# A change to a kernel

A Trainium2 kernel in raw Bass. Each change is traced through the code before it is run; then its result is given, and at the end why.

## The inputs

From the reference program:

~~~python
kernel_name = 'mk_adaln_d2_jaxref_r8_a68f01'
~~~

The reference program's inputs, by name, type and shape:

~~~text
L0_attn_embedded: float32 [1, 2048, 128]
L0_attn_Wq: float32 [128, 128]
L0_attn_bq: float32 [128]
L0_attn_Wk: float32 [128, 128]
L0_attn_bk: float32 [128]
L0_attn_Wv: float32 [128, 128]
L0_attn_bv: float32 [128]
L0_attn_gamma: float32 [128]
L0_attn_beta: float32 [128]
L0_ffn_ln1_w: float32 [128]
L0_ffn_ln2_w: float32 [128]
L0_ffn_wqkv: float32 [192, 128]
L0_ffn_wo: float32 [128, 128]
L0_ffn_gate_w: float32 [8, 128]
L0_ffn_w13: float32 [8, 512, 128]
L0_ffn_w2: float32 [8, 128, 256]
L0_c: float32 [1, 128]
L0_wmod: float32 [128, 768]
L1_attn_qw: float32 [128, 128]
L1_attn_kw: float32 [128, 128]
L1_attn_vw: float32 [128, 128]
L1_attn_ow: float32 [128, 128]
L1_ffn_wqkv: float32 [2, 128, 1536]
L1_ffn_q_scale: float32 [2, 64]
L1_ffn_k_scale: float32 [2, 64]
L1_ffn_wo: float32 [2, 512, 128]
L1_ffn_ln_g: float32 [2, 128]
L1_ffn_ln_b: float32 [2, 128]
L1_ffn_w1: float32 [2, 128, 682]
L1_ffn_b1: float32 [2, 682]
L1_ffn_w2: float32 [2, 341, 128]
L1_ffn_b2: float32 [2, 128]
L1_c: float32 [1, 128]
L1_wmod: float32 [128, 768]
~~~

## The kernel

This version passes the check below. Parts that the changes do not touch are left out, as marked.

~~~python
from contextlib import ExitStack
import concourse.bass as bass
from concourse import mybir
F32 = mybir.dt.float32
BF16 = mybir.dt.bfloat16
F32R = mybir.dt.float32r
I32 = mybir.dt.int32
ACT = mybir.ActivationFunctionType
ALU = mybir.AluOpType
AX = mybir.AxisListType
P = 128
S = 2048
NT = S // P
BANK = 512
NC = S // BANK
NH = 16
HD = P // NH
# ... lines 18 to 26 stand in the diff
NPROBS = 3
VW = HD + 1
PART = S * NH // P
NE, FF = 8, 256
LH, LD = 8, 64
INNER = LH * LD
NPAIR = LH // 2
WINDOW = 64
KEYS = P + WINDOW
HID = int(P * 4 * 2 / 3)
LN_EPS = 1e-5
NEG = -1e30
def chunk(c):
    return slice(c * BANK, (c + 1) * BANK)
def bank(psum, n, wide=1):
    return psum[:, n * BANK:(n + wide) * BANK]
def load_inputs(nc, psum, x, x_T, ident, loads):
    with ExitStack() as ctx:
        x_tok = ctx.enter_context(nc.sbuf_tensor("x_tok", [P, NT, P], F32))
        turned = [bank(psum, c) for c in range(NC)]
        x_in = ctx.enter_context(nc.semaphore("x_in"))
        loaded = ctx.enter_context(nc.semaphore("loaded"))
        turned_full = ctx.enter_context(nc.semaphore("turned_full"))
        x_done = ctx.enter_context(nc.semaphore("x_done"))
        block = ctx.enter_context(nc.Block())
        here, there = loads[0::2], loads[1::2]
        @block.sync
        def _(sp):
            sp.dma_start(x_tok[:, :, :], x[0].rearrange("(t p) f -> p t f", p=P)).then_inc(x_in, 16)
            sp.dma_start(ident[0], ident[1]).then_inc(x_in, 16)
            for to, source in here:
                sp.dma_start(to, source).then_inc(loaded, 16)
            sp.wait_ge(loaded, 16 * len(loads))
        @block.scalar
        def _(act):
            for to, source in there:
                act.dma_start(to, source).then_inc(loaded, 16)
        @block.tensor
        def _(pe):
            pe.wait_ge(x_in, 32)
            for t in range(NT):
                m = nc.tensor.transpose(turned[t // 4][:, t % 4 * P:(t % 4 + 1) * P], x_tok[:, t, :], ident[0])
                if t % 4 == 3:
                    m.then_inc(turned_full, 1)
        @block.vector
        def _(dve):
            for c in range(NC):
                dve.wait_ge(turned_full, c + 1)
                nc.vector.tensor_copy(x_T[:, chunk(c)], turned[c][:, :]).then_inc(x_done, 1)
def store_output(nc, psum, x_T, out, ident):
    with ExitStack() as ctx:
        x_tok = ctx.enter_context(nc.sbuf_tensor("out_tok", [P, NT, P], F32))
        turned = [bank(psum, c) for c in range(NC)]
        turned_full = ctx.enter_context(nc.semaphore("out_turned_full"))
        tok_done = ctx.enter_context(nc.semaphore("tok_done"))
        stored = ctx.enter_context(nc.semaphore("stored"))
        block = ctx.enter_context(nc.Block())
        @block.tensor
        def _(pe):
            for t in range(NT):
                m = nc.tensor.transpose(turned[t // 4][:, t % 4 * P:(t % 4 + 1) * P], x_T[:, t * P:(t + 1) * P], ident)
                if t % 4 == 3:
                    m.then_inc(turned_full, 1)
        @block.vector
        def _(dve):
            for c in range(NC):
                dve.wait_ge(turned_full, c + 1)
                nc.vector.tensor_copy(x_tok[:, 4 * c:4 * c + 4, :], turned[c][:, :].rearrange("p (t f) -> p t f", f=P)).then_inc(tok_done, 1)
        @block.sync
        def _(sp):
            for c in range(NC):
                sp.wait_ge(tok_done, c + 1)
                sp.dma_start(out[0, c * BANK:(c + 1) * BANK, :].rearrange("(t p) f -> p t f", p=P),
                             x_tok[:, 4 * c:4 * c + 4, :]).then_inc(stored, 16)
            sp.wait_ge(stored, 16 * NC)
def modulation(nc, psum, layers, mod, gamma, beta, gated):
    NL = len(layers)
    with ExitStack() as ctx:
        c_silu = ctx.enter_context(nc.sbuf_tensor("c_silu", [P, NL], F32))
        sign = ctx.enter_context(nc.sbuf_tensor("gate_sign", [P, NL, 2], F32))
# ... lines 107 to 138 left out
def norm(nc, psum, name, src_T, out_T, averages, eps, scale, shift=None, add_to=None):
    centred = shift is not None
    centring, mean_rows, first_rows = averages[:, 0:P], averages[:, P:P + 32], averages[:, 2 * P:3 * P]
    with ExitStack() as ctx:
        sb = lambda n, s: ctx.enter_context(nc.sbuf_tensor(f"{name}_{n}", s, F32))
# ... lines 144 to 148 left out
        sem = lambda n: ctx.enter_context(nc.semaphore(f"{name}_{n}"))
# ... lines 150 to 160 left out
        def _(pe):
# ... lines 162 to 169 left out
            for c in range(NC):
                rows = slice(32 * c, 32 * c + 32)
# ... lines 172 to 203 left out
def project(nc, psum, name, h_T, wq, wk, wv, q_dram, k_dram, v_aug, bias=None, rope=None):
    NB = 3
    with ExitStack() as ctx:
        raw = [[bank(psum, 2 * b + n) for n in range(2)] for b in range(2)]
        v_ps = [bank(psum, 4 + b) for b in range(2)]
        sb = lambda n: ctx.enter_context(nc.sbuf_tensor(f"{name}_{n}", [P, NB, BANK], F32))
        full, turn = sb("full"), sb("turn")
        piece = ctx.enter_context(nc.sbuf_tensor(f"{name}_piece", [P, NB, 2, BANK], F32))
        sem = lambda n: ctx.enter_context(nc.semaphore(f"{name}_{n}"))
# ... lines 213 to 293 left out
        sem = lambda n: ctx.enter_context(nc.semaphore(f"{name}_{n}"))
# ... lines 295 to 320 left out
                pe.wait_ge(regroup_done, NC)
                for h in range(NH):
                    last = nc.tensor.transpose(front[h // 4][:, h % 4 * P:(h % 4 + 1) * P], regrouped[:, h, :], ident)
                    if h % 4 == 3:
                        last.then_inc(out_full, 1)
        @block.vector
        def _(dve):
            nc.vector.reciprocal(inv[:, :], den).then_inc(inv_done, 1)
            for c in range(NC):
                dve.wait_ge(den_full, c + 1)
                nc.vector.tensor_tensor(z_T[:, chunk(c)], z_T[:, chunk(c)], front[c], ALU.mult).then_inc(z_done, 1)
            if wo is None:
                for n in range(NC):
                    dve.wait_ge(turned_full, n + 1)
                    nc.vector.tensor_copy(regrouped[:, :, :].rearrange("r h (g d) -> r g h d", d=HD)[:, 4 * n:4 * n + 4],
                                          back[n].rearrange("r (g h d) -> r g h d", g=4, d=HD)).then_inc(regroup_done, 1)
            for c in range(NC):
                dve.wait_ge(out_full, c + 1)
                if wo is not None:
                    nc.vector.scalar_tensor_tensor(x_T[:, chunk(c)], back[c], gate, x_T[:, chunk(c)], ALU.mult, ALU.add)
                else:
                    nc.vector.tensor_tensor(z_T[:, chunk(c)], x_T[:, chunk(c)], front[c], ALU.add)
class Plan:
    def __init__(self, causal):
        self.causal = causal
        if causal:
            self.units = [(g, c) for g in range(NG) for c in (range(NC) if g % 2 == 0 else reversed(range(NC)))]
        else:
            self.units = [(g, c) for g in range(NG) for c in range(NC)]
        self.blocks = [4 * (c + 1) if causal else NT for g, c in self.units]
        self.steps = [(u, kb) for u in range(len(self.units)) for kb in range(self.blocks[u])]
        self.first_step = [sum(self.blocks[:u]) for u in range(len(self.units) + 1)]
        tiles = [[(u, qt, pr, kc, i) for qt in range(4) for pr in range(2) for kc in range(c + 1 if causal else NC) for i in range(2)]
                 for u, (g, c) in enumerate(self.units)]
        self.stream = []
        self.turn_at = []
        self.done_at = []
        for u, mine in enumerate(tiles):
            for n, tile in enumerate(mine):
                if u > 0 and n == BEHIND:
                    self.turn_at.append(len(self.stream))
                    self.stream.append((u - 1,))
                self.stream.append(tile)
            self.done_at.append(len(self.stream))
        self.turn_at.append(len(self.stream))
        self.stream.append((len(tiles) - 1,))
        self.begun_at = [next(e for e, item in enumerate(self.stream) if item[0] == u and len(item) > 1) for u in range(len(tiles))]
    def issued_by(self, u, share):
        at = [min(len(self.stream), t + 1 + SPARE) for t in self.turn_at] + [len(self.stream)]
        return at[u] + round((at[u + 1] - at[u]) * share)
    def width(self, qt, c, kc):
        return (qt + 1) * P if self.causal and kc == c else BANK
    def from_column(self, u, kb):
        return max(0, kb - 4 * self.units[u][1]) * P if self.causal else 0
    def on_diagonal(self, u, kb):
        return kb // 4 == self.units[u][1]
def attention(nc, psum, name, causal, scale, q_dram, k_dram, v_aug, z_dram, z_T, den, ident, mask=None):
    plan = Plan(causal)
    units, steps, stream = plan.units, plan.steps, plan.stream
    NU, NS = len(units), len(steps)
    with ExitStack() as ctx:
        sb = lambda n, s, d=F32: ctx.enter_context(nc.sbuf_tensor(f"{name}_{n}", s, d))
        sem = lambda n: ctx.enter_context(nc.semaphore(f"{name}_{n}"))
        k_rows = [sb(f"k_rows{b}", [P, 2, S]) for b in range(2)]
        q_rows = [sb(f"q_rows{b}", [P, 2, BANK]) for b in range(NQ)]
        probs = [sb(f"probs{b}", [P, 2, 2, BANK]) for b in range(NPROBS)]
        part_max = [sb(f"part_max{b}", [P, 16, 4]) for b in range(2)]
        neg_max = [sb(f"neg_max{b}", [P, 2, 8]) for b in range(2)]
        max_pieces = [sb(f"max_pieces{b}", [P, 2, 2, 8]) for b in range(2)]
        max_rows = [sb(f"max_rows{b}", [32, P]) for b in range(2)]
        z_sb = [sb(f"z_sb{b}", [P, BANK]) for b in range(2)]
        masked = [sb(f"masked{b}", [P, BANK], BF16) for b in range(NRING)] if causal else None
        diag = None if causal else [sb(f"diag{b}", [P, 2, 2, P]) for b in range(2)]
        one_only = None if causal else sb("one_only", [P, VW])
        ones, zeros = sb("ones", [16, BANK]), sb("zeros", [16, P])
        st = [bank(psum, 2 * pr, 2).rearrange("p (i q) -> p i q", i=2) for pr in range(2)]
        ring = [bank(psum, 4 + b) for b in range(NRING)]
        z_ps = bank(psum, 7)
        k_in = [sem(f"k_in{b}") for b in range(2)]
        q_in = [sem(f"q_in{b}") for b in range(NQ)]
# ... lines 401 to 406 stand in the diff
        v_set = sem("v_set")
        ring_full = sem("ring_full")
        ring_free = sem("ring_free")
        neg_done = sem("neg_done")
        high_done = sem("high_done")
        low_done = sem("low_done")
        st_full = sem("st_full")
        st_free = sem("st_free")
        diag_done = sem("diag_done")
        pv_done = sem("pv_done")
# ... lines 417 to 422 stand in the diff
        @block.sync
        def _(sp):
            def set_ones(b):
                for i in range(2):
                    row = 64 * i + PROD
                    sp.dma_start(k_rows[b][row:row + 2, :, :].rearrange("n p s -> n (p s)"), ones[:, :]).then_inc(ones_in[b], 16)
            def zero_max(u):
                for i in range(2):
                    row = 64 * i + PROD
                    sp.dma_start(q_rows[u % NQ][row:row + 2, :, :].rearrange("n p s -> n (p s)"), zeros[:, :]).then_inc(zeros_in[u % NQ], 16)
            def load_k(g):
                for i in range(2):
                    for a in range(2):
                        rows = slice(64 * i + 16 * a, 64 * i + 16 * a + 16)
                        sp.dma_start(k_rows[g % 2][rows, :, :].rearrange("r p s -> r (p s)"),
                                     k_dram.rearrange("n (g i d p) s -> g i n d (p s)", g=NG, i=2, p=2)[g, i]).then_inc(k_in[g % 2], 16)
            def load_q(u):
                g, c = units[u]
                for i in range(2):
                    for a in range(2):
                        rows = slice(64 * i + 16 * a, 64 * i + 16 * a + 16)
                        piece = q_dram[a, c].rearrange("(g i d p) s -> g i d (p s)", g=NG, i=2, p=2)[g, i]
                        sp.dma_start(q_rows[u % NQ][rows, :, :].rearrange("r p s -> r (p s)"),
                                     piece.unsqueeze(0).to_broadcast([2, HD, 2 * BANK])).then_inc(q_in[u % NQ], 16)
            def put_max(u):
                sp.wait_ge(ring_free, plan.turn_at[u] + 1)
                for i in range(2):
                    row, at = 64 * i + PROD, i * 16
                    sp.dma_start(q_rows[u % NQ][row:row + 2, :, :].rearrange("o p (t q) -> o (p t) q", q=P),
                                 max_rows[u % 2][at:at + 16, :]).then_inc(m_in[u % NQ], 16)
            def store_z(u):
                g, c = units[u]
                sp.wait_ge(z_free, u + 1)
                for j in range(4):
                    h = 4 * g + j
# ... lines 458 to 474 stand in the diff
                last_of_group = u + 1 == NU or units[u + 1][0] != g
                if u + NQ < NU or (last_of_group and g + 2 < NG):
                    sp.wait_ge(st_full, 2 * plan.first_step[u + 1])
                if u + NQ < NU:
                    zero_max(u + NQ)
                    load_q(u + NQ)
                if last_of_group and g + 2 < NG:
                    load_k(g + 2)
            store_z(NU - 1)
            for b in range(2):
                sp.wait_ge(z_out[b], ZOUT * (NU // 2))
            of_heads = z_dram.rearrange("(h r) s -> h r s", r=HD + 1)
            for n in range(4):
                some = slice(n * NH // 4, (n + 1) * NH // 4)
                sp.dma_start(z_T[n * P // 4:(n + 1) * P // 4, :], of_heads[some, 0:HD, :]).then_inc(z_in, 16)
            sp.dma_start(den, of_heads[:, HD, :].rearrange("h (a s) -> h a s", s=PART)).then_inc(z_in, 16)
# ... lines 491 to 496 stand in the diff
                    for pr in range(2):
                        mine = probs[s % NPROBS][:, pr, :, at:at + P]
                        pool.wait_ge(st_free, 2 * s + pr + 1)
                        if causal:
                            nc.gpsimd.affine_select(mine, mine, [[0, 2], [1, P]], ALU.is_ge, 0.0, base=0,
                                                    channel_multiplier=-1).then_inc(diag_done, 1)
                        else:
                            n = diag_number[s]
                            if n >= 2 and pr == 0:
                                pool.wait_ge(pv_done, diagonals[n - 2] + 1)
                            nc.gpsimd.affine_select(diag[n % 2][:, pr, :, :], mine, [[0, 2], [-1, P]], ALU.is_ge, 0.0, base=0,
# ... lines 508 to 513 stand in the diff
            nc.vector.memset(v_aug[:, :, :, HD:HD + 1], 1.0).then_inc(v_set, 1)
            if not causal:
                nc.vector.memset(one_only[:, 0:HD], 0.0).then_inc(v_set, 1)
                nc.vector.memset(one_only[:, HD:HD + 1], 1.0).then_inc(v_set, 1)
            def negate(u):
                dve.wait_ge(ring_free, plan.done_at[u])
                parts = units[u][1] + 1 if causal else NC
                nc.vector.tensor_reduce(neg_max[u % 2][:, :, :].rearrange("p i x -> p (i x)"), part_max[u % 2][:, :, 0:parts],
                                        AX.X, ALU.max, negate=True).then_inc(neg_done, 1)
            def high(u):
                dve.wait_ge(neg_done, u + 1)
                nc.vector.tensor_scalar(max_pieces[u % 2][:, :, 0, :].bitcast(I32), neg_max[u % 2][:, :, :].bitcast(I32), HIGH, None,
                                        ALU.bitwise_and).then_inc(high_done, 1)
            def low(u):
                dve.wait_ge(high_done, u + 1)
                nc.vector.tensor_tensor(max_pieces[u % 2][:, :, 1, :], neg_max[u % 2][:, :, :], max_pieces[u % 2][:, :, 0, :],
                                        ALU.subtract).then_inc(low_done, 1)
            for e, (u, *tile) in enumerate(stream):
                dve.wait_ge(ring_full, e + 1)
                if tile:
                    qt, pr, kc, i = tile
                    c = units[u][1]
                    w = plan.width(qt, c, kc)
                    column = part_max[u % 2][:, (2 * i + pr) * 4 + qt, kc:kc + 1]
                    if causal and kc == c:
                        nc.vector.tensor_tensor_reduce(masked[e % NRING][:, 0:w], ring[e % NRING][:, 0:w], mask[:, BANK - w:BANK], 1.0, NEG,
                                                       ALU.add, ALU.max, column).then_inc(ring_free, 1)
                    else:
                        nc.vector.tensor_reduce(column, ring[e % NRING][:, 0:w], AX.X, ALU.max).then_inc(ring_free, 1)
                else:
                    if u >= 2:
                        dve.wait_ge(m_in[(u - 2) % NQ], MIN_ * ((u - 2) // NQ + 1))
                    nc.vector.tensor_copy(max_rows[u % 2][:, :], ring[e % NRING][0:32, 0:P]).then_inc(ring_free, 1)
                for before in range(NU):
                    if before < NU - 1:
                        if e == plan.done_at[before]:
                            negate(before)
                        if e == plan.done_at[before] + 1:
                            high(before)
                        if e == plan.done_at[before] + 2:
                            low(before)
                    elif e == plan.done_at[before] - 1:
                        negate(before)
                        high(before)
                        low(before)
        @block.scalar
        def _(act):
            for u in range(2):
                g, c = units[u]
                for i in range(2):
                    for a in range(2):
                        rows = slice(64 * i + 16 * a, 64 * i + 16 * a + 16)
# ... lines 566 to 576 stand in the diff
                    act.wait_ge(z_out[u % 2], ZOUT * (u // 2))
                nc.scalar.activation(z_sb[u % 2][:, :], z_ps[:, :], ACT.Copy).then_inc(z_free, 1)
            for s, (u, kb) in enumerate(steps):
                at = plan.from_column(u, kb)
                if s >= NPROBS:
                    act.wait_ge(pv_done, s - NPROBS + 1)
                for pr in range(2):
                    act.wait_ge(st_full, 2 * s + pr + 1)
                    nc.scalar.activation(probs[s % NPROBS][:, pr, :, at:BANK], st[pr][:, :, at:BANK], ACT.Exp, scale=scale).then_inc(st_free, 1)
                    if pr == 0 and u > 0 and kb == 2:
                        take_z(u - 1)
            take_z(NU - 1)
        @block.tensor
        def _(pe):
            issued = [0]
            def maxima(count):
                for e in range(issued[0], count):
                    u, *tile = stream[e]
                    if tile:
                        qt, pr, kc, i = tile
# ... lines 597 to 603 stand in the diff
                        if e >= NRING:
                            pe.wait_ge(ring_free, e - NRING + 1)
                        w = plan.width(qt, c, kc)
                        rows = slice(64 * i, 64 * i + ROWS)
                        nc.tensor.matmul(ring[e % NRING][:, 0:w], q_rows[u % NQ][rows, pr, qt * P:(qt + 1) * P].bitcast(F32R),
                                         k_rows[g % 2][rows, pr, kc * BANK:kc * BANK + w].bitcast(F32R), start=True, stop=True,
                                         skip_group_check=True).then_inc(ring_full, 1)
                    else:
                        pe.wait_ge(low_done, u + 1)
                        pe.wait_ge(ring_free, e - NRING + 1)
                        nc.tensor.transpose(ring[e % NRING][0:32, 0:P], max_pieces[u % 2][:, :, :, :].rearrange("p i n x -> p (i n x)"),
                                            ident).then_inc(ring_full, 1)
                issued[0] = max(issued[0], count)
            def scores(s, pr):
                u, kb = steps[s]
                g, c = units[u]
                at = plan.from_column(u, kb)
                if s > 0:
                    pe.wait_ge(st_free, 2 * (s - 1) + pr + 1)
                for i in range(2):
                    rows = slice(64 * i, 64 * i + ROWS)
                    m = nc.tensor.matmul(st[pr][:, i, at:BANK], k_rows[g % 2][rows, pr, kb * P:(kb + 1) * P].bitcast(F32R),
                                         q_rows[u % NQ][rows, pr, at:BANK].bitcast(F32R), start=True, stop=True, skip_group_check=True)
                m.then_inc(st_full, 1)
            def products(s):
                u, kb = steps[s]
                at = plan.from_column(u, kb)
                first, last = kb == 0, kb == plan.blocks[u] - 1
                if s == 0:
                    pe.wait_ge(z_clear, 1)
                    pe.wait_ge(v_set, 1 if causal else 3)
                if first and u > 0:
                    pe.wait_ge(z_free, u)
                pe.wait_ge(st_free, 2 * s + 2)
                if plan.on_diagonal(u, kb):
                    pe.wait_ge(diag_done, 2 * diag_number[s] + 2)
                heads = [(j, 4 * units[u][0] + j, probs[s % NPROBS][:, j // 2, j % 2, :]) for j in range(4)]
                rows = lambda j: slice(32 * j, 32 * j + VW)
                middle = BANK if causal else min(BANK, max(0, kb - 4 * units[u][1]) * P)
                if middle < BANK:
                    for j, h, p in heads:
                        m = nc.tensor.matmul(z_ps[rows(j), middle:BANK], one_only[:, :], p[:, middle:BANK], start=first, stop=last,
                                             skip_group_check=True)
                if middle > at:
                    for j, h, p in heads:
                        m = nc.tensor.matmul(z_ps[rows(j), at:middle], v_aug[:, kb, h, :], p[:, at:middle], start=first, stop=last,
                                             skip_group_check=True)
                if not causal and plan.on_diagonal(u, kb):
                    n = diag_number[s] % 2
                    for j, h, p in heads:
                        m = nc.tensor.matmul(z_ps[32 * j:32 * j + HD, middle:middle + P], v_aug[:, kb, h, 0:HD], diag[n][:, j // 2, j % 2, :],
                                             start=False, stop=last, skip_group_check=True)
                m.then_inc(pv_done, 1)
            maxima(plan.issued_by(0, 0))
            for s, (u, kb) in enumerate(steps):
                if kb == 0:
                    pe.wait_ge(m_in[u % NQ], MIN_ * (u // NQ + 1))
                scores(s, 0)
                scores(s, 1)
                maxima(plan.issued_by(u, (kb + 0.5) / plan.blocks[u]))
                if s >= 2:
                    products(s - 2)
                maxima(plan.issued_by(u, (kb + 1) / plan.blocks[u]))
            products(NS - 2)
            products(NS - 1)
def router(nc, psum, h_T, gate_w, rank, ident, w_rows):
    with ExitStack() as ctx:
        sb = lambda n, d=F32: ctx.enter_context(nc.sbuf_tensor(f"route_{n}", [P, NT, NE], d))
        logits, is_top, order, taken, left = sb("logits"), sb("is_top"), sb("order"), [sb("first"), sb("second")], sb("left")
        share = sb("share")
        col = lambda n: ctx.enter_context(nc.sbuf_tensor(f"route_{n}", [P, NT], F32))
        top, best, gap, odds, total, w1, w2 = [col("top1"), col("top2")], col("best"), col("gap"), col("odds"), col("total"), col("w1"), col("w2")
        pieces = ctx.enter_context(nc.sbuf_tensor("route_pieces", [P, NT, NPIECE, NE], BF16))
        logit_ps = bank(psum, 0)[:, 0:NT * NE].rearrange("p (t e) -> p t e", e=NE)
        row_ps = [bank(psum, 1 + b)[0:NPIECE * NE, :].bitcast(BF16) for b in range(2)]
        logits_full = ctx.enter_context(nc.semaphore("logits_full"))
        rows_clear = ctx.enter_context(nc.semaphore("rows_clear"))
        step = ctx.enter_context(nc.semaphore("route_step"))
        gap_done = ctx.enter_context(nc.semaphore("gap_done"))
        odds_done = ctx.enter_context(nc.semaphore("odds_done"))
# ... lines 684 to 703 left out
        def _(dve):
            nc.vector.memset(w_rows[:, :], 0.0).then_inc(rows_clear, 1)
# ... lines 706 to 745 left out
            dve.wait_ge(rows_clear, 1)
# ... lines 747 to 749 left out
def experts(nc, psum, h_T, w13, w2, w_rows, pick, y_T, x_T, gate):
    with ExitStack() as ctx:
        g_ps, u_ps, w_ps = ([bank(psum, 2 * n + b) for b in range(2)] for n in range(3))
        out_ps = bank(psum, 6)
        sb = lambda n, k: [ctx.enter_context(nc.sbuf_tensor(f"moe_{n}{b}", [P, BANK], F32)) for b in range(k)]
        silu, up, act_w = sb("silu", 2), sb("up", 2), sb("act_w", 4)
        total = sb("total", 1)[0]
        sem = lambda n: ctx.enter_context(nc.semaphore(f"moe_{n}"))
# ... lines 758 to 838 left out
def local_project(nc, psum, name, hs_T, w_in, w_v, tables, scales, pair_rows, pair_spread, q_T, k_T, v_tok, q_scale):
    with ExitStack() as ctx:
        sb = lambda n, s: ctx.enter_context(nc.sbuf_tensor(f"{name}_{n}", s, F32))
        sem = lambda n: ctx.enter_context(nc.semaphore(f"{name}_{n}"))
# ... lines 843 to 884 left out
        def _(pe):
# ... lines 886 to 893 left out
            for g, (c, n) in enumerate(items):
# ... lines 895 to 909 left out
                if n == N - 1:
                    for t in range(4):
                        if c + t > 0:
                            pe.wait_ge(v_done, c * 4 + t)
                        tokens = slice(c * BANK + t * P, c * BANK + (t + 1) * P)
# ... lines 915 to 993 left out
def local_attend(nc, psum, name, q_T, k_T, v_tok, q_scale, w_out, bands, ident, ident_bf, x_T):
    with ExitStack() as ctx:
        sb = lambda n, s, d=F32: ctx.enter_context(nc.sbuf_tensor(f"{name}_{n}", s, d))
        sem = lambda n: ctx.enter_context(nc.semaphore(f"{name}_{n}"))
# ... lines 998 to 1029 left out
        heads_of = lambda u: slice(4 * u, 4 * u + 4)
# ... lines 1031 to 1075 left out
        def _(pe):
# ... lines 1077 to 1104 left out
            def outputs(t, b):
# ... lines 1106 to 1109 left out
                for m in range(NPAIR):
                    for half in range(2):
                        r = slice(half * LD, (half + 1) * LD)
                        nc.tensor.matmul(o_ps[r, m * P:(m + 1) * P], v_own[b][:, (2 * m + half) * LD:(2 * m + half + 1) * LD], own_T[b][:, 2 * m + half, :],
                                         start=True, stop=False, skip_group_check=True)
                    for half in range(2):
                        r = slice(half * LD, (half + 1) * LD)
# ... lines 1117 to 1206 left out
def feed_forward(nc, psum, name, u_T, w1, b1, w2, b2, x_T):
    parts = [min(P, HID - n * P) for n in range(-(-HID // P))]
    NP = len(parts)
    with ExitStack() as ctx:
# ... lines 1211 to 1213 left out
        sem = lambda n: ctx.enter_context(nc.semaphore(f"{name}_{n}"))
# ... lines 1215 to 1241 left out
        def _(act):
            for i, (c, n) in enumerate(work):
                act.wait_ge(up_full, i + 1)
                r = slice(0, parts[n])
                nc.scalar.activation(gelu[i % 2][r, :], g_ps[i % 2][r, :], ACT.Gelu, bias=b1[r, 1, n:n + 1]).then_inc(gelu_done, 1)
        @block.vector
        def _(dve):
# ... lines 1249 to 1251 left out
            for i, (c, n) in enumerate(work):
# ... lines 1253 to 1255 left out
                r = slice(0, parts[n])
# ... lines 1257 to 1266 left out
def forward(nc, a, out):
    with ExitStack() as ctx:
        sb = lambda n, s, d=F32: ctx.enter_context(nc.sbuf_tensor(n, s, d))
# ... lines 1270 to 1276 left out
        full = lambda t: t[tuple(slice(None) for _ in t.shape)]
# ... lines 1278 to 1371 left out
def constants():
# ... lines 1373 to 1375 left out
    c = {"ident": np.eye(P, dtype=f32), "averages": np.zeros((P, 3 * P), f32)}
# ... lines 1377 to 1385 left out
    pick = np.zeros((P, NE, P), bf16)
# ... lines 1387 to 1393 left out
    seen = (j <= i[:, None]) & (j >= i[:, None] - WINDOW)
# ... lines 1395 to 1408 left out
    base = ((half + f32(0.4 * LD)) / f32(1.4 * LD)).astype(f32)
# ... lines 1410 to 1415 left out
def layout(np, i):
# ... lines 1417 to 1443 left out
    padded = lambda x: np.concatenate([x, np.zeros((*x.shape[:-2], parts * P - HID, x.shape[-1]), x.dtype)], axis=-2)
    a["b_up"] = cont(padded(i["L1_ffn_b1"].reshape(2, 2, HID, 1)).reshape(2, 2, parts, P).transpose(3, 0, 1, 2))
    a["w_down"] = cont(padded(i["L1_ffn_w2"]).reshape(2, parts, P, P).transpose(2, 0, 1, 3))
    one = {"gamma": i["L0_attn_gamma"], "beta": i["L0_attn_beta"], "bq": i["L0_attn_bq"][rows], "bk": i["L0_attn_bk"][rows],
           "ln1": i["L0_ffn_ln1_w"], "ln2": i["L0_ffn_ln2_w"]}
# ... lines 1449 to 1468 left out
~~~

## The check

Each version is built for the chip and then run in the instruction-level simulator with its race detector on. The run must end, and the outputs must be finite and agree with the reference within bounds. A version can fail by a data race, a semaphore race, a deadlock, NaN or inf, wrong values, a read of memory that it has not written, or a refusal by the build. The simulator fills memory that was never written with NaN and refuses most reads of bytes that still belong to an earlier tile. The race detector takes semaphore waits and drains, with what follows from them, as order. Queue order serves between TensorE's matmuls and transposes, except in the row-tile case below; on another engine it does not order a compute instruction's write after an earlier compute instruction's read, whatever the distance. It also counts as data races, when nothing orders them, two engines on one PSUM bank and 32-partition quadrant, reads included; two matmuls from different row tiles of one tiling mode into one bank and quadrant; and two Pool instructions in which different Q7 cores both read or both write the same 16 partitions, the cores being counted from each operand's start partition. A wait on an engine's compute instruction covers its earlier compute instructions. Most reads of SBUF or PSUM bytes last written under another tensor's name are refused, padding included.

## Change 1, to the kernel above

~~~diff
--- before.py
+++ after.py
@@ -18,9 +18,10 @@
 NPIECE = 3
 HIGH = -4096
 PROD = 4 * HD
-ROWS = PROD + 2
+ROWS = 2 * PROD
 NG = 4
 NQ = 4
+NK = 2
 NRING = 3
 BEHIND = 6
 SPARE = 10
@@ -401,6 +402,8 @@
         m_in = [sem(f"m_in{b}") for b in range(NQ)]
         z_out = [sem(f"z_out{b}") for b in range(2)]
         fill_set = sem("fill_set")
+        rows_clear = sem("rows_clear")
+        more_clear = sem("more_clear")
         ones_in = [sem(f"ones_in{b}") for b in range(2)]
         zeros_in = [sem(f"zeros_in{b}") for b in range(NQ)]
         z_clear = sem("z_clear")
@@ -417,6 +420,7 @@
         z_free = sem("z_free")
         z_in = sem("z_in")
         QIN, KIN, MIN_, ZOUT = 16 * 4, 16 * 4, 16 * 2, 16 * 4
+        MORE = 2 * (NQ - 2 + NK - 1)
         diagonals = [s for s, (u, kb) in enumerate(steps) if plan.on_diagonal(u, kb)]
         diag_number = {s: n for n, s in enumerate(diagonals)}
         block = ctx.enter_context(nc.Block())
@@ -458,17 +462,17 @@
                     sp.dma_start(z_dram[h * (HD + 1):(h + 1) * (HD + 1), chunk(c)], z_sb[u % 2][32 * j:32 * j + HD + 1, :]).then_inc(z_out[u % 2], 16)
             load_k(0)
             sp.wait_ge(fill_set, 2)
+            sp.wait_ge(rows_clear, 2)
             set_ones(0)
             load_q(2)
-            zero_max(2)
             put_max(0)
             load_q(3)
-            zero_max(3)
             for u, (g, c) in enumerate(units):
                 if u + 1 < NU:
                     put_max(u + 1)
                 if u == 0:
                     load_k(1)
+                    sp.wait_ge(more_clear, MORE)
                     set_ones(1)
                 if u > 0:
                     store_z(u - 1)
@@ -491,6 +495,13 @@
             sp.wait_ge(z_in, 16 * 5)
         @block.gpsimd
         def _(pool):
+            for i in range(2):
+                spare = slice(64 * i + PROD, 64 * i + ROWS)
+                for b in range(2, NQ):
+                    nc.gpsimd.memset(q_rows[b][spare, :, :], 0.0).then_inc(more_clear, 1)
+                for b in range(1, NK):
+                    nc.gpsimd.memset(k_rows[b][spare, :, :], 0.0).then_inc(more_clear, 1)
+            pool.wait_ge(more_clear, MORE)
             for s, (u, kb) in enumerate(steps):
                 if plan.on_diagonal(u, kb):
                     at = kb % 4 * P
@@ -508,6 +519,13 @@
                                                     channel_multiplier=1).then_inc(diag_done, 1)
         @block.vector
         def _(dve):
+            for i in range(2):
+                spare = slice(64 * i + PROD, 64 * i + ROWS)
+                nc.vector.memset(k_rows[0][spare, :, :], 0.0).then_inc(rows_clear, 1)
+            for i in range(2):
+                spare = slice(64 * i + PROD, 64 * i + ROWS)
+                for b in range(2):
+                    nc.vector.memset(q_rows[b][spare, :, :], 0.0).then_inc(rows_clear, 1)
             nc.vector.memset(zeros[:, :], 0.0).then_inc(fill_set, 1)
             nc.vector.memset(ones[:, :], 1.0).then_inc(fill_set, 1)
             nc.vector.memset(z_ps[:, :], 0.0).then_inc(z_clear, 1)
@@ -566,11 +584,6 @@
                         piece = q_dram[a, c].rearrange("(g i d p) s -> g i d (p s)", g=NG, i=2, p=2)[g, i]
                         act.dma_start(q_rows[u][rows, :, :].rearrange("r p s -> r (p s)"),
                                       piece.unsqueeze(0).to_broadcast([2, HD, 2 * BANK])).then_inc(q_in[u], 16)
-                if u == 0:
-                    act.wait_ge(fill_set, 1)
-                for i in range(2):
-                    row = 64 * i + PROD
-                    act.dma_start(q_rows[u][row:row + 2, :, :].rearrange("n p s -> n (p s)"), zeros[:, :]).then_inc(zeros_in[u], 16)
             def take_z(u):
                 act.wait_ge(pv_done, plan.first_step[u + 1])
                 if u >= 2:
@@ -597,7 +610,12 @@
                         g, c = units[u]
                         if e == plan.begun_at[u]:
                             pe.wait_ge(q_in[u % NQ], QIN * (u // NQ + 1))
-                            pe.wait_ge(zeros_in[u % NQ], 32 * (u // NQ + 1))
+                            if u == 0:
+                                pe.wait_ge(rows_clear, 6)
+                            if u == 2:
+                                pe.wait_ge(more_clear, MORE)
+                            if u >= NQ:
+                                pe.wait_ge(zeros_in[u % NQ], 32 * (u // NQ))
                             if u == 0 or units[u - 1][0] != g:
                                 pe.wait_ge(k_in[g % 2], KIN * (g // 2 + 1))
                                 pe.wait_ge(ones_in[g % 2], 32)
~~~

### Trace

1. Hunks in order.
 - Constants: `ROWS` goes from `PROD + 2` to `2 * PROD`. With `HD = 128 // 16 = 8`, `PROD = 32`, this is 34 to 64. `NK = 2` is new.
 - New semaphores `rows_clear` and `more_clear`, prefixed with the attention's name.
 - `MORE = 2 * (NQ - 2 + NK - 1)` = 6.
 - SP: waits `rows_clear` 2 before `set_ones(0)`, drops `zero_max(2)` and `zero_max(3)`, waits `more_clear` before `set_ones(1)`.
 - Pool: six memsets on spare rows of `q_rows[2]`, `q_rows[3]`, `k_rows[1]`, then a wait on itself.
 - DVE: six memsets on spare rows of `k_rows[0]`, `q_rows[0]`, `q_rows[1]`.
 - ACT: loses its zeroing DMAs and the `fill_set` wait.
 - PE: `rows_clear` 6 at u = 0, `more_clear` at u = 2, and `zeros_in` only for u >= 4, at `32 * (u // NQ)`.

2. Row shapes. `rows = slice(64 * i, 64 * i + ROWS)` is now 0..63 and 64..127, in range of 128. Contraction is 64 at start partitions 0 and 64, legal row positions by the Trainium skill's TensorE page. `spare` is 32..63 and 96..127. `spare` starts at quadrant boundaries and holds 32 partitions, and a memset has no input to misalign. Pool writes SBUF only. The tensors do not grow, so no space sum is due.

3. Who writes each newly read row? Each matmul on q and k reads rows 34..63 (i = 0) or 98..127 (i = 1), in addition to the old rows.
 - k, b = 0: DVE memset of `k_rows[0][spare, :, :]`, both i.
 - k, b = 1: Pool, `range(1, NK)` gives b = 1, both i.
 - q, b = 0, 1: DVE, `range(2)`. q, b = 2, 3: Pool, `range(2, NQ)`.
 The slices cover both `pr` and the full free dimension, under the tensors' own names. Rows 0..31 and 64..95 come from the load DMAs as before. All 64 rows of all six buffers have a writer.

4. Values. Rows 32 and 33 of k become ones by `set_ones`; rows 34..63 stay 0.0, and q rows 34..63 stay 0.0, since `zero_max` and `put_max` touch only `row:row + 2`. Products are 0 × 0, so the sums are unchanged. For the first maxima of units 0..3, q rows 32 and 33 are zeros from memset instead of from DMA. Later units get `zero_max`. Does a later `load_k` or `load_q` overwrite spare rows? Their rows are `64 * i + 16 * a` for 16, ending at 31 or 95. No.

5. Counts. DVE increments `rows_clear` in order: two for `k_rows[0]`, then 2 × 2 for q, total 6. SP's threshold 2 therefore means exactly the two k memsets; PE's 6 means all. Pool increments per i: 2 + 1 = 3, total 6 = `MORE`. Each semaphore has one incrementing engine, so no threshold can be met by a different mix. `zeros_in[0]`: the first increments are now from `zero_max(4)`, two DMAs × 16 = 32, and PE at u = 4 waits 32 × 1. At u = 8 it waits 64, after `zero_max(8)`. At u = 15: `zeros_in[3]` needs 96, and the writers u = 7, 11, 15 give 96. The old count carried one more round, which the removed initial zeroing supplied, so the two agree.

6. Ordering of memset and DMA on rows 32 and 33.
 - `set_ones(0)` follows `sp.wait_ge(rows_clear, 2)`.
 - `set_ones(1)` follows `sp.wait_ge(more_clear, MORE)`.
 - `put_max(0)` writes `q_rows[0]` after `ring_free` `turn_at[0] + 1`; those increments are on DVE compute instructions issued after the memsets, and a wait on an engine's compute instruction covers its earlier compute ones. `put_max(1)` likewise.
 - `put_max(2)` runs at loop u = 1, after the `more_clear` wait at u = 0. `put_max(3)` is later still.
 - `zero_max(4)` follows `st_full` for all of unit 0, whose scores waited `m_in`.
 `load_q(2)` and `load_q(3)` may run beside Pool memsets, but in disjoint partitions.

7. Ordering of memset before PE reads. The first ring matmul is u = 0, where `begun_at[0]` = 0 and PE waits `rows_clear` 6, covering q 0, q 1 and k 0. Unit 1 follows on the same queue. Unit 2 waits `more_clear` at its first tile, and unit 3 follows it. Is there a read of `k_rows[1]` before that? Group 1 begins at u = 4, after the u = 2 wait, and also after `ones_in[1]`, which SP issues past its own `more_clear` wait. Scores come after maxima of the same unit in PE order through `m_in`.

8. Pool cores. A memset starting at partition 32 gives its partitions 32..63 to cores 0 and 1 as counted from the operand start; the one at 96 gives 96..127 to cores 0 and 1. An `affine_select` over 128 partitions gives 32..63 to cores 2 and 3. Different cores thus write the same partition ranges: is that a race? The Trainium skill's GPSIMD page states that consecutive Pool instructions are no barrier between cores and that a semaphore wait on the producer's completion is. `pool.wait_ge(more_clear, MORE)` stands between the sixth memset and the first select. Among the memsets, each 16-partition range is always met by the same core.

9. Could the SP wait stall? SP reaches `more_clear` after `put_max(1)`, which needs `ring_free` at `turn_at[1] + 1`, inside unit 2. Unit 2 on PE needs `q_in[2]` (from `load_q(2)`, already issued), `k_rows[0]`, and `more_clear` from Pool. Pool waits on nothing before its memsets. DVE's new memsets also wait on nothing. Unit 4 needs `zero_max(4)`, issued just before `load_q(4)`, which it already needed. No cycle appears.

10. Removed waits. ACT's `fill_set` wait served only its own zero DMAs. SP still waits `fill_set` 2 before using `ones` or `zeros`; later `zero_max` calls follow it. The new semaphore pair at the router, also called `rows_clear`, has a plain name while this one is `f"{name}_rows_clear"`.

11. Row tiles and banks. i = 0 and i = 1 sit in different row tiles as before. `st[pr][:, i, ...]` puts them in separate banks, and ring entries e and e + 1 use different banks of three, with reuse behind `ring_free`. Widening K from 34 to 64 stays inside each 64-row half, so the tiles do not come to overlap.

12. One open point: operands bitcast to `F32R` now include rows written directly by memset, where earlier all such rows came by DMA. The Trainium skill does not say that the producer's engine matters for a matmul operand, and 0.0 needs no rounding. This remains an unknown of the builder, not a printed fault.

13. Weighing. No race, count error, unwritten row or cycle was found. The riskiest new accesses are the Pool memsets, against both the selects and PE's reads of `q_rows[2]`; `pool.wait_ge(more_clear, MORE)` and PE's `u == 2` wait close them. The forecast is a pass, with a small remainder for a build refusal of the memset-written `F32R` rows.

Verdict before the run: it passes the check (chance of passing: 82 in 100).

### Result

The version passed the check. It also gave the right result on a Trainium2 chip.

## Why change 1 passed

A near version failed with a data race:

~~~text
RaceCondition: Serialization hazard (Pool instruction with Q7 core 0 writing SBUF partitions 32-47 then Pool instruction with Q7 core 2 writing SBUF partitions 32-47): the earlier instruction is Pool instruction #16 and engine Pool is only synchronized with Pool instructions through #13 when the current instruction issues; two Q7 cores both reading, or both writing, the same 16 SBUF partitions at the same time can corrupt data and hang the Pool engine (seen on trn2 hardware). Make the Pool engine wait for the earlier instruction's completion before it issues the current one.
Earlier instruction:
[cut]
~~~

From that version to this one:

~~~diff
--- before.py
+++ after.py
@@ -502,4 +502,5 @@
                 for b in range(1, NK):
                     nc.gpsimd.memset(k_rows[b][spare, :, :], 0.0).then_inc(more_clear, 1)
+            pool.wait_ge(more_clear, MORE)
             for s, (u, kb) in enumerate(steps):
                 if plan.on_diagonal(u, kb):
~~~

The easiest place to break is the Pool stream. Each spare memset starts at partition 32 or 96, so Q7 cores, counted from the operand's start, split it as cores 0 and 1. The later `affine_select` spans 128 partitions from 0, so partitions 32-47 belong to core 2 there. Two cores would write one 16-partition block, and Pool order alone does not hold them apart.

`pool.wait_ge(more_clear, MORE)` closes this: six memsets, `MORE` = 2 * (4 - 2 + 2 - 1) = 6, each incrementing once. Without that one line the run stopped with core 0 then core 2 writing 32-47, Pool "only synchronized with Pool instructions through #13". The message does not name the operations; the earlier is likely a memset at partition 32, the later likely the first `affine_select`. The PE wait on `more_clear` comes only at `u == 2`, and a select waits on `st_free` of its own step, so early selects get no cover from it.

The deciding rule comes from the message; the GPSIMD page agrees that consecutive Pool instructions are no barrier between cores.

The other new reads are covered too: `rows_clear` 6 before the first matmul, `more_clear` before unit 2; on SP, `rows_clear` 2 stands before `set_ones(0)` and `more_clear` before `set_ones(1)`.

The trace in hindsight. The forecast was right. Step 8 decided it: it named the memset's cores 0 and 1 against the select's cores 2 and 3 on partitions 32 to 63, and the Pool wait between them, which is exactly the pair of cores that the near version's message reports for 32-47. One remark in step 10 is false, without effect on the forecast: the router's `rows_clear` is a single semaphore that the kernel already had, not a new pair; the names do differ, as the step says. Recounted: six increments on each clearing semaphore, and 96 on `zeros_in[3]` at u = 15 from units 7, 11 and 15. Step 12's doubt about memset-written `F32R` rows is settled for this build, which accepted them. The chip run gave the right result.

To carry over. When memsets on a partition sub-range are added to the Pool engine ahead of full-height Pool instructions, count the Q7 cores from each operand's start and look for a completion wait between the two, since consecutive Pool instructions do not order different cores.
